# A change to a kernel

A Trainium2 kernel in raw Bass. Each change is traced through the code before it is run; then its result is given, and at the end why.

## The kernel

This version passes the check below. Parts that the changes do not touch are left out, as marked.

~~~python
import numpy as np
import concourse.bass as bass
from concourse import mybir
from contextlib import ExitStack, contextmanager
FP32, BF16, I32 = mybir.dt.float32, mybir.dt.bfloat16, mybir.dt.int32
FP32R = mybir.dt.float32r
ALU, ACT, AX = mybir.AluOpType, mybir.ActivationFunctionType, mybir.AxisListType
B, S, D = 8, 64, 512
T = B * S
P = 128
KC = D // P
M = 1601
MT = -(-M // P)
MP = MT * P
MLAST = M - (MT - 1) * P
HALF = [(0, 6), (6, MT - 6)]
# ... lines 17 to 47 left out
SQ = ["ident", "ones_d", "ones", "causal0", "causal1", "earlier", "rot"]
class Marks:
    def __init__(self):
        self.at, self.per = {}, {}
class Steps:
# ... lines 53 to 55 left out
    def load(self, key, name=None, by=16):
        self.count[key] = self.count.get(key, 0) + by
# ... lines 58 to 60 left out
    def step(self, name=None, by=1):
        return self.load(self.own_key, name, by)
    def same(self, name, other=None):
        self.new.at[name] = self.new.at[other] if other else (self.own_key, self.count[self.own_key], self.inside)
    def done(self, name, back=0):
        key, n, loop = self.marks.at.get(name, (self.own_key, 1, None))
        per, reps = self.marks.per.get((loop, key), (0, 1))
        if loop is None:
            return self.sems[key], n
        if loop == self.inside:
            assert n - per * back >= 0, (name, n, per)
            return self.sems[key], n - per * back + self.i * per
        return self.sems[key], n + per * (reps - 1)
    def last(self, *names, back=0):
        last = {}
        for name in names:
            key, n, _ = self.marks.at.get(name, (self.own_key, 1, None))
            if n >= last.get(key, (0, None))[0]:
# ... lines 79 to 81 left out
        self.new.at[name] = (key, self.count[key], loop)
    def own(self):
        n = self.count.get(self.own_key, 0)
        if self.inside is not None:
            n = n + self.i * self.marks.per.get((self.inside, self.own_key), (0, 1))[0]
        return self.sems[self.own_key], n
    @contextmanager
    def loop(self, eng, name, reps):
        before = dict(self.count)
# ... lines 91 to 94 left out
        for key, n in list(self.count.items()):
            per = n - before.get(key, 0)
# ... lines 97 to 104 left out
def build(nc, marks, new, t, stages=(1, 2, 3, 4, 5, 6)):
    ctx = ExitStack()
    with ctx:
# ... lines 108 to 113 left out
        X = sb("X", [P, KC, T])
        TS = [sb(f"T{k}", [P, KC, T]) for k in range(6)]
        ring = [sb(f"ring{s}", [P, KC, D]) for s in range(RING)]
        RA, RB, RC = (sb(n, [P, MT * D]) for n in ("RA", "RB", "RC"))
        n0 = HALF[0][1]
        CT = [RA[:, 0:KC * n0 * P].rearrange("p (c m) -> p c m", c=KC),
              RA[:, KC * n0 * P:KC * MP].rearrange("p (c m) -> p c m", c=KC)]
        CN = [RB[:, 0:n0 * D].rearrange("p (m d) -> p m d", d=D),
              RB[:, n0 * D:MT * D].rearrange("p (m d) -> p m d", d=D)]
# ... lines 123 to 127 left out
        C = {n: sq[:, k, :] for k, n in enumerate(SQ)}
# ... lines 129 to 131 left out
        kconv = sb("kconv", [P, KC, S])
        RN = sb("RN", [P, B, MT])
# ... lines 134 to 136 left out
        misc = sb("misc", [P, 512])
# ... lines 138 to 140 left out
        PTs = sb("PTs", [P, MT, P])
# ... lines 142 to 148 left out
        CL = [part("C_low0", "RA", 0, n0 * P), part("C_low1", "RA", n0 * P / D, HALF[1][1] * P)]
        CH = [part("C_high0", "T4", 0, n0 * P), part("C_high1", "T0", 0, HALF[1][1] * P)]
# ... lines 151 to 160 left out
        PS = ctx.enter_context(nc.psum_tensor("PS", [P, 8, 512], FP32))
# ... lines 162 to 189 left out
        slot, before, place = {}, {}, 0
        last = [None] * RING
        for name, tile in order:
# ... lines 193 to 199 left out
            else:
                slot[name] = OWN_SLOT.get(name, place % RING)
# ... lines 202 to 204 left out
        before_wk_high = before.get("s4.wo")
# ... lines 206 to 227 left out
        bank_reader = {}
        def linear_pe(pe, at, tag, terms, banks, outs, after=(), chunks=None):
            for due in at.last(*after):
                pe.wait_ge(*due)
            for n, oc in enumerate(outs):
                k = banks[n % len(banks)]
                if bank_reader.get(k):
# ... lines 235 to 255 left out
        def norm_var(pe, at, tag, squared):
            if bank_reader.get(6):
                pe.wait_ge(*at.done(bank_reader[6]))
            for c in range(KC):
                pe.wait_ge(*at.done(f"{tag}.square.{c}"))
                mm = pe.matmul(bank(6), C["ones_d"], squared[:, c, :], start=(c == 0), stop=(c == KC - 1))
            mm.then_inc(*at.step(f"{tag}.var"))
            bank_reader[6] = f"{tag}.root"
        def token_sums(pe, at, done, x, ready, cols):
            for c in range(KC):
                if c < len(ready):
                    pe.wait_ge(*at.done(ready[c]))
                for u in range(NTG):
                    mm = pe.matmul(PS[u * HD:(u + 1) * HD, 6, cols], C["ones_d"][:, 0:HD], x[:, c, u * P:(u + 1) * P],
                                   start=(c == 0), stop=(c == KC - 1))
            mm.then_inc(*at.step(done))
        def spread(k0):
            return PS[:, k0:k0 + NTG, 3 * P:4 * P]
        def by_group(a):
            return a.rearrange("p (u t) -> p u t", u=NTG)
        def spread_pe(pe, at, done, ready, x, k0):
            pe.wait_ge(*at.done(ready))
            for u in range(NTG):
                r = slice(u * HD, (u + 1) * HD)
                mm = pe.matmul(PS[:, k0 + u, 3 * P:4 * P], C["ident"][r, u * HD:u * HD + 1].broadcast_to([HD, P]), x[r, :], start=True, stop=True)
            mm.then_inc(*at.step(done))
        def norm_mean(pe, at, tag, x, after, k0=0):
            if bank_reader.get(6):
                pe.wait_ge(*at.done(bank_reader[6]))
            token_sums(pe, at, f"{tag}.mean", x, after, slice(0, P))
            for k in range(k0, k0 + NTG):
                if k != 6 and bank_reader.get(k):
# ... lines 288 to 292 left out
        def norm_scale(pe, at, tag, k0=0):
# ... lines 294 to 302 left out
        def norm_act(act, at, tag, eps, xc):
            act.activation(unread[:, :], C["ident"][:, 0:1], ACT.Sqrt).then_inc(*at.step())
# ... lines 305 to 308 left out
        def norm_centre(dve, at, tag, x, xc, k0=0):
# ... lines 310 to 312 left out
            for c in range(KC):
                dve.tensor_tensor(by_group(xc[:, c, :]), by_group(x[:, c, :]), spread(k0), ALU.subtract).then_inc(*at.step(f"{tag}.centred.{c}"))
        def norm_inverse(dve, at, tag):
            dve.wait_ge(*at.done(f"{tag}.root"))
            dve.reciprocal(RSTD, RSTD).then_inc(*at.step(f"{tag}.inverse"))
        def norm_apply(dve, at, tag, xc, y, w=None, b=None, k0=0):
            dve.wait_ge(*at.done(f"{tag}.scale"))
            for c in range(KC):
                if w:
                    op = dve.scalar_tensor_tensor(out=by_group(y[:, c, :]), in0=by_group(xc[:, c, :]), scalar=v(w, c), in1=spread(k0),
                                                    op0=ALU.mult, op1=ALU.mult)
                else:
                    op = dve.tensor_tensor(by_group(y[:, c, :]), by_group(xc[:, c, :]), spread(k0), ALU.mult)
# ... lines 326 to 330 left out
        def norm_dve(dve, at, tag, x, y, w=None, b=None, xc=None, k0=0):
# ... lines 332 to 334 left out
        def triple(pe, ps, high, w, c, oc, xh, xl, start, stop):
            a, b = high[:, c, oc * P:(oc + 1) * P], ring_part[slot[w]][:, c, oc * P:(oc + 1) * P]
            pe.matmul(ps, a, xh, start=start, stop=False)
            pe.matmul(ps, a, xl, start=False, stop=False)
            return pe.matmul(ps, b, xh, start=False, stop=stop)
        SL, SN, UP, RG, ZG = TS[0], TS[1], TS[2], TS[3], TS[4]
# ... lines 341 to 347 stand in the diff
        PAIRS = B // 2
        PBANK = (0, 1, 7, 0)
        GATES = (0, 2, 1)
# ... lines 351 to 357 stand in the diff
               for r in (RA, RB)]
        CN0 = RC[:, 0:MT * D].rearrange("p (m d) -> p m d", d=D)
        CN1 = [TS[k // 4][:, k % 4, :] for k in range(12, 24)] + [PR[:, 1, 0:D]]
        def cn(u, m):
            return CN1[m] if u else CN0[:, m, :]
        def pair(a, b):
# ... lines 364 to 367 left out
        def s1_pool(pool, at):
            def transposed(L, b, u, h):
                m0, n = HALF[h][0] * P, SCOLS[h][1][1]
                pool.dma_start(CT1[u][h][:, :, 0:n], t["ctxT"][b * 2 + u, :, :, m0:m0 + n])\
                    .then_inc(*at.load(f"ctxT_loaded{u}{h}", f"{L}.ct{h}.{u}.{b}"))
            def natural(L, b, u, h):
                m0, mt = HALF[h]
                if u == 0:
                    pool.dma_start(CN0[:, m0:m0 + mt - h, :], t["ctxN"][b * 2, :, m0:m0 + mt - h, :])\
                        .then_inc(*at.load(f"ctxN_loaded{u}{h}", f"{L}.cn{h}.{u}.{b}"))
                    if h:
                        pool.dma_start(CN0[0:MLAST, MT - 1, :], t["ctxN"][b * 2, 0:MLAST, MT - 1, :])\
# ... lines 380 to 385 left out
                if h:
                    pool.dma_start(CN1[MT - 1][0:MLAST, :], t["ctxN"][b * 2 + 1, 0:MLAST, MT - 1, :])\
                        .then_inc(*at.load(f"ctxN_loaded{u}{h}", f"{L}.cn{h}.{u}.{b}"))
            for x in (CN0[:, MT - 1, :], CN1[MT - 1], ss[:, M:MP]):
# ... lines 390 to 399 left out
            for it in range(3):
                L, N = f"s1.{it}", f"s1.{it + 1}"
                for b in range(PAIRS - 1):
# ... lines 403 to 411 left out
                for h in (0, 1):
                    pool.wait_ge(*at.done(f"{L}.U{h}.{PAIRS - 2}"))
                    for u in (0, 1):
                        natural(L, PAIRS - 1, u, h)
                if it == 2:
                    continue
                pool.wait_ge(*at.done(f"{L}.cn1.1.{PAIRS - 1}"))
                if it == 0:
                    pool.wait_ge(*at.done(f"s1.m{GATES[-1]}.stored"))
                for h in (0, 1):
                    pool.wait_ge(*at.done(f"{L}.S{h}.{PAIRS - 1}"))
                    transposed(N, 0, 1, h)
                for h in (0, 1):
                    pool.wait_ge(*at.done(f"{L}.U{h}.{PAIRS - 1}"))
# ... lines 426 to 432 left out
        def s1_pe(pe, at):
            def merged(j, kcs):
                g = GATES[j]
                for kc in kcs:
                    k = MBANK[j][kc]
                    if bank_reader.get(k):
# ... lines 439 to 449 left out
            def product(oc):
# ... lines 451 to 454 left out
                if bank_reader.get(k):
# ... lines 456 to 460 left out
            norm_mean(pe, at, "s1.ln", X, [], 2)
# ... lines 462 to 469 left out
            for it in range(3):
# ... lines 471 to 487 left out
                def transposes(b, h):
                    m0, mt = HALF[h]
# ... lines 490 to 492 left out
                    for k in (4, 5):
                        if bank_reader.get(k):
                            pe.wait_ge(*at.done(bank_reader[k]))
                        bank_reader[k] = f"{L}.st{h}.{b}"
                    for j in range(mt):
                        mm = pe.transpose(PS[:, 4 + j // 4, j % 4 * P:(j % 4 + 1) * P], ss[:, (m0 + j) * P:(m0 + j + 1) * P], C["ident"])
                    mm.then_inc(*at.step(f"{L}.T{h}.{b}"))
                def updates(b, h):
                    m0, mt = HALF[h]
                    pe.wait_ge(*at.done(f"{L}.ar{h}.{b}"))
                    for u in (0, 1):
                        pe.wait_ge(*at.done(f"{L}.cn{h}.{u}.{b}"))
                    if h == 0 and bank_reader.get(6):
                        pe.wait_ge(*at.done(bank_reader[6]))
                    for m in range(m0, m0 + mt):
                        for u in (0, 1):
# ... lines 509 to 521 stand in the diff
                        pe.wait_ge(*at.done(bank_reader[7]))
                    for c in range(KC):
                        mm = pe.transpose(PS[:, 7, c * P:(c + 1) * P], UN[:, c * P:(c + 1) * P], C["ident"])
                    mm.then_inc(*at.step(f"{L}.UT.{b}"))
                    bank_reader[7] = f"{L}.ut.{b}"
                if it:
                    pe.wait_ge(*at.done(f"{L}.G"))
                for oc in range(KC):
                    if bank_reader.get(oc):
# ... lines 531 to 542 left out
                def recurrent(k, between=None):
# ... lines 544 to 546 left out
                    for oc in range(KC):
                        if k == 1 and oc == 2:
                            turn(PAIRS - 1)
                        if oc == 1 and between:
                            between()
                        if first and bank_reader.get(banks + oc):
# ... lines 553 to 565 left out
                def ahead_of(b, between=None):
                    if b == PAIRS:
# ... lines 568 to 572 left out
                for b in range(PAIRS):
# ... lines 574 to 578 left out
                    elif it == 0 and b + 1 < PAIRS:
# ... lines 580 to 583 left out
                    elif it == 0:
# ... lines 585 to 588 left out
                        merged(2, (3,))
                        ahead_of(PAIRS)
                    else:
                        transposes(b, 0)
                        if b:
                            turn(b - 1)
# ... lines 595 to 601 stand in the diff
            def product_out(oc):
                act.wait_ge(*at.done(f"s1.G.{oc}"))
                act.activation(wt("s1.0.G")[:, oc, :], bank(PBANK[oc]), ACT.Copy, scale=v("slot_w", oc)).then_inc(*at.step(f"s1.G.{oc}.out"))
            def merged_out(j, kcs):
                g = GATES[j]
                for kc in kcs:
                    act.wait_ge(*at.done(f"s1.m{g}.{kc}"))
                    if j == 0:
                        act.wait_ge(*at.done("s1.0.qb.1"))
                    if j == 1:
                        act.wait_ge(*at.done(f"s1.m{GATES[0]}.stored"))
                    act.activation(SPARE[j][kc], bank(MBANK[j][kc]).rearrange("p (c k) -> p c k", c=KC), ACT.Copy,
                                   scale=v("in_w", kc)).then_inc(*at.step(f"s1.m{g}.{kc}.out"))
                    act.wait_ge(*at.own())
                    act.dma_start(scratch[1 + g][:, kc, :].rearrange("p (c k) -> p c k", c=KC), SPARE[j][kc])\
                        .then_inc(*at.load(f"merged_stored{g}", f"s1.m{g}.stored"))
            def q_out(L, oc):
                act.wait_ge(*at.done(f"{L}.q.{oc}"))
                act.activation(SN[:, oc, :], bank(oc), ACT.Copy, scale=inws[:, oc:oc + 1]).then_inc(*at.step(f"{L}.q.{oc}.out"))
            def squares(b, h):
                m0, mt = HALF[h]
                act.wait_ge(*at.done(f"s1.0.cn{h}.0.{b}"))
                for m in range(m0, m0 + mt):
                    act.activation(unused[m % 2], cn(0, m), ACT.Square, accum_out=ssq[:, 0, m:m + 1]).then_inc(*at.step(f"s1.0.ssq.{b}"))
                    act.wait_ge(sems["scalar_done"], at.count["scalar_done"] - 1)
            def root(b):
                act.wait_ge(*at.done(f"s1.0.msq.{b}"))
                act.activation(ssq, ssq, ACT.Sqrt).then_inc(*at.step(f"s1.0.root.{b}"))
            act.activation(unread[:, :], C["ident"][:, 0:1], ACT.Sqrt).then_inc(*at.step())
            for c in range(KC):
# ... lines 632 to 639 left out
            for it in range(3):
                L = f"s1.{it}"
                if it:
                    act.activation(unread[:, :], C["ident"][:, 0:1], ACT.Sqrt).then_inc(*at.step())
# ... lines 644 to 650 left out
                if it:
                    act.wait_ge(*at.done(f"s1.{it - 1}.qb.{PAIRS - 1}"))
# ... lines 653 to 655 left out
                def scores_out(b, h):
                    m0, mt = HALF[h]
# ... lines 658 to 667 left out
                def exps(b, h):
                    m0, mt = HALF[h]
                    x = A_[:, m0:m0 + mt, :]
# ... lines 671 to 686 left out
                    root(0)
                scores_out(0, 0)
                scores_out(0, 1)
                for b in range(PAIRS):
                    if it == 0 and b:
# ... lines 692 to 704 stand in the diff
                    exps(b, 1)
                    if it == 0 and b == 0:
                        merged_out(0, range(KC))
                    if b + 1 < PAIRS:
                        scores_out(b + 1, 0)
                        scores_out(b + 1, 1)
                    if it == 0 and b == 1:
                        merged_out(1, (1, 2, 3))
                    if it == 0 and b == 2:
                        merged_out(2, (0, 1))
                    if b == PAIRS - 2:
# ... lines 716 to 720 left out
                updates_out(PAIRS - 1)
# ... lines 722 to 754 left out
        def diagonals_act(act, at, which):
            act.wait_ge(*at.done("s2.response"))
            for n in which:
# ... lines 758 to 760 left out
                for j in range(g * LAGS, (g + 1) * LAGS):
                    act.activation(diag(c, j), C["ident"], ACT.Copy, scale=kconv[:, c, j:j + 1]).then_inc(*at.step(f"s2.diag.{c}.{g}"))
        def response_dve(dve, at):
            dve.wait_ge(*at.done("s2.powers"))
            dve.tensor_reduce(kconv[:, :, :].rearrange("p c j -> p j c"), pw, AX.X, ALU.add).then_inc(*at.step())
            dve.wait_ge(*at.own())
            dve.tensor_tensor(kconv[:, :, 0:1], kconv[:, :, 0:1], vec[:, VAT["D"]:VAT["D"] + 4].unsqueeze(2), ALU.add).then_inc(*at.step("s2.response"))
            dve.wait_ge(*at.own())
        def s1_dve(dve, at):
            dve.tensor_tensor(bsum[:, :], vec[:, VAT["bih"]:VAT["bih"] + 12], vec[:, VAT["bhh"]:VAT["bhh"] + 12], ALU.add)\
                .then_inc(*at.step("s1.bsum"))
            dve.tensor_scalar(inws[:, :], vec[:, VAT["in_w"]:VAT["in_w"] + 4], D ** -0.5, None, ALU.mult)\
                .then_inc(*at.step("s1.inws"))
            norm_dve(dve, at, "s1.ln", X, SL, xc=SN, k0=2)
            def squares(b, h):
                m0, mt = HALF[h]
                dve.wait_ge(*at.done(f"s1.0.cn{h}.1.{b}"))
                for m in range(m0, m0 + mt):
                    dve.wait_ge(*at.own())
                    dve.scalar_tensor_tensor(out=unused[2], in0=cn(1, m), scalar=1.0, in1=cn(1, m), op0=ALU.mult, op1=ALU.mult,
                                             accum_out=ssq[:, 1, m:m + 1]).then_inc(*at.step())
            def inverse_rms(b):
                dve.wait_ge(*at.done(f"s1.0.ssq.{b}"))
                dve.wait_ge(*at.own())
                dve.tensor_scalar(ssq, ssq, 1.0 / D, 1e-6, ALU.mult, ALU.add).then_inc(*at.step(f"s1.0.msq.{b}"))
                dve.wait_ge(*at.done(f"s1.0.root.{b}"))
                dve.reciprocal(RN[:, 2 * b:2 * b + 2, :], ssq).then_inc(*at.step())
                dve.wait_ge(*at.own())
            def grouped(a):
                return a.rearrange("p m (u k) -> p (m u) k", u=2)
            def scale_of(b, h):
                m0, mt = HALF[h]
                return RN[:, 2 * b:2 * b + 2, m0:m0 + mt].rearrange("p u m -> p m u").unsqueeze(3).broadcast_to([P, mt, 2, S])
            def spread(a, mt):
                return a[:, 0:2 * mt].unsqueeze(2).broadcast_to([P, 2 * mt, S])
            for it in range(3):
                L = f"s1.{it}"
                dve.wait_ge(*at.done(f"{L}.rms.root"))
                dve.reciprocal(rstd[:, :], rstd[:, :]).then_inc(*at.step())
                dve.wait_ge(*at.own())
                def slots(b):
# ... lines 802 to 805 left out
                    dve.tensor_tensor(QP, pair(SN, b), rstd[:, b * P:(b + 1) * P].unsqueeze(1).broadcast_to([P, KC, P]), ALU.mult)\
                        .then_inc(*at.step(f"{L}.qb.{b}"))
                def shifted(b, h):
                    m0, mt = HALF[h]
                    x, mx = A_[:, m0:m0 + mt, :], stat[h]
                    dve.wait_ge(*at.done(f"{L}.T{h}.{b}"))
                    dve.tensor_tensor(x.rearrange("p m (u k) -> p m u k", u=2),
                                      PS[:, 4:6, :].rearrange("p a n -> p (a n)")[:, 0:mt * P].rearrange("p (m u k) -> p m u k", u=2, k=S),
                                      scale_of(b, h), ALU.mult).then_inc(*at.step(f"{L}.st{h}.{b}"))
                    dve.wait_ge(*at.own())
                    dve.tensor_reduce(mx[:, 0:2 * mt], grouped(x), AX.X, ALU.max).then_inc(*at.step())
                    dve.wait_ge(*at.own())
                    dve.tensor_tensor(grouped(x), grouped(x), spread(mx, mt), ALU.subtract).then_inc(*at.step(f"{L}.sub{h}.{b}"))
                def below_maxima(b, h):
                    m0, mt = HALF[h]
                    x, mx = A_[:, m0:m0 + mt, :], stat[h]
                    raw = PS[:, 4:6, :].rearrange("p a n -> p (a n)")[:, 0:mt * P].rearrange("p (g k) -> p g k", k=S)
                    dve.wait_ge(*at.done(f"{L}.T{h}.{b}"))
                    dve.tensor_reduce(mx[:, 0:2 * mt], raw, AX.X, ALU.max).then_inc(*at.step())
                    dve.wait_ge(*at.own())
                    dve.tensor_tensor(grouped(x), raw, spread(mx, mt), ALU.subtract).then_inc(*at.step(f"{L}.st{h}.{b}"))
                def scaled(b, h):
                    m0, mt = HALF[h]
                    y = A_[:, m0:m0 + mt, :].rearrange("p m (u k) -> p m u k", u=2)
                    dve.wait_ge(*at.own())
                    dve.tensor_tensor(y, y, scale_of(b, h), ALU.mult).then_inc(*at.step(f"{L}.sub{h}.{b}"))
                def weights(b, h):
                    m0, mt = HALF[h]
                    x, sm = A_[:, m0:m0 + mt, :], stat[2 + h]
                    dve.wait_ge(*at.done(f"{L}.exp{h}.{b}"))
                    dve.tensor_reduce(sm[:, 0:2 * mt], grouped(x), AX.X, ALU.add).then_inc(*at.step())
                    dve.wait_ge(*at.own())
                    dve.reciprocal(sm[:, 0:2 * mt], sm[:, 0:2 * mt]).then_inc(*at.step())
                    dve.wait_ge(*at.own())
                    if h:
                        if it == 0 and b == 0:
# ... lines 842 to 858 stand in the diff
                    if b:
                        dve.wait_ge(*at.done(f"{L}.UT.{b - 1}"))
                    dve.tensor_scalar(UN, bank(6), rden, None, ALU.mult).then_inc(*at.step(f"{L}.un.{b}"))
                def low(k):
                    w = f"{L}.{GRU[k][0]}"
                    dve.wait_ge(*at.done(w + ".high"))
# ... lines 865 to 873 left out
                    below_maxima(0, 0)
                    below_maxima(0, 1)
                for b in range(PAIRS):
                    for h in (0, 1):
                        if it == 0:
# ... lines 879 to 884 stand in the diff
                        slots(b + 2)
                    if b == PAIRS - 2:
                        if it == 0:
                            dve.wait_ge(*at.done(f"s1.m{GATES[1]}.stored"))
                        for c in range(KC):
# ... lines 890 to 892 left out
                    if b + 1 < PAIRS:
# ... lines 894 to 901 left out
                normalise(PAIRS - 1)
# ... lines 903 to 907 left out
                for c in range(KC):
                    dve.wait_ge(*at.done(f"{L}.gh.{c}"))
                    dve.wait_ge(*at.done(f"{L}.r.{c}.out"))
                    dve.scalar_tensor_tensor(out=UP[:, c, :], in0=bank(4 + c), scalar=v("bhh", 8 + c), in1=RG[:, c, :],
                                             op0=ALU.add, op1=ALU.mult).then_inc(*at.step(f"{L}.gh.{c}.out"))
# ... lines 913 to 921 left out
                for c in range(KC):
                    dve.wait_ge(*at.done(f"{L}.n.{c}"))
                    dve.tensor_tensor(RG[:, c, :], SL[:, c, :], UP[:, c, :], ALU.subtract).then_inc(*at.step())
                    if it == 2:
                        dve.tensor_tensor(X[:, c, :], X[:, c, :], UP[:, c, :], ALU.add).then_inc(*at.step())
                for c in range(KC):
                    dve.wait_ge(*at.done(f"{L}.z.{c}.out"))
                    dve.wait_ge(*at.own())
                    dve.tensor_tensor(RG[:, c, :], RG[:, c, :], ZG[:, c, :], ALU.mult).then_inc(*at.step())
                    dve.wait_ge(*at.own())
                    if it == 2:
                        dve.tensor_tensor(X[:, c, :], X[:, c, :], RG[:, c, :], ALU.add).then_inc(*at.step(f"x1.{c}"))
# ... lines 934 to 939 left out
        def expert_pe(pe, at, tag, w, ahead=None, between=None, turned={}):
# ... lines 941 to 953 left out
            def output(s, k):
                pe.wait_ge(*at.done(w(k) + ".low"))
                for oc in range(KC):
                    if s == 0 and bank_reader.get(4 + oc):
# ... lines 958 to 976 left out
        def expert_high(act, at, w, k, ahead=None):
# ... lines 978 to 987 left out
        def expert_act(act, at, tag, w, func, bias, raw, made, ahead=None, w_ahead=None, between=None):
# ... lines 989 to 1012 left out
        def expert_dve(dve, at, tag, w, raw, made, between=None):
# ... lines 1014 to 1038 left out
        def s2_pool(pool, at):
            pool.wait_ge(*at.done("s2.decay"))
            pool.tensor_tensor(pw[:, 0], abc[:, 1], abc[:, 2], ALU.mult).then_inc(*at.step())
            for j in range(1, S):
                pool.wait_ge(*at.own())
                pool.tensor_tensor(pw[:, j], pw[:, j - 1], abc[:, 0], ALU.mult).then_inc(*at.step("s2.powers"))
            expert_low(pool, at, FFN, 0)
        def s2_pe(pe, at):
            norm_mean(pe, at, "s2.ln", X, chunk_steps("x1.") if 1 in stages else ["x"])
            norm_squares(pe, at, "s2.ln", TS[5])
            for k in range(4, 8):
                if k != 6 and bank_reader.get(k):
# ... lines 1051 to 1055 left out
            for c in CONV_PE:
                if bank_reader.get(c):
# ... lines 1058 to 1089 left out
        def s2_dve(dve, at):
            if 1 not in stages:
                response_dve(dve, at)
            norm_centre(dve, at, "s2.ln", X, R2)
            norm_inverse(dve, at, "s2.ln")
            dve.wait_ge(*at.own())
            dve.tensor_tensor(RSTD2, RSTD, RSTD, ALU.mult).then_inc(*at.step())
            dve.wait_ge(*at.own())
            dve.tensor_tensor(RSTD2, RSTD2, PS[:, 6, P:2 * P], ALU.mult).then_inc(*at.step("s2.ln1.var"))
            dve.wait_ge(*at.done("s2.ln1.root"))
            dve.reciprocal(RSTD2, RSTD2).then_inc(*at.step())
            dve.wait_ge(*at.own())
            dve.tensor_tensor(RSTD2, RSTD2, RSTD, ALU.mult).then_inc(*at.step("s2.ln1.inverse"))
            norm_apply(dve, at, "s2.ln1", R2, N2, "ln_w", "ln_b")
            for c, b0, b1 in dve_shares:
                dve.tensor_scalar(Y2[:, c, b0 * S:b1 * S], N2[:, c, b0 * S:b1 * S], kconv[:, c, 0:1], None, ALU.mult).then_inc(*at.step("s2.conv"))
            for j in range(1, S):
                for c, b0, b1 in dve_shares:
                    dve.wait_ge(sems["vector_done"], at.count["vector_done"] - len(dve_shares) + 1)
                    dve.scalar_tensor_tensor(out=y[:, c, b0:b1, j:S], in0=xn[:, c, b0:b1, 0:S - j], scalar=kconv[:, c, j:j + 1],
                                                 in1=y[:, c, b0:b1, j:S], op0=ALU.mult, op1=ALU.add).then_inc(*at.step("s2.conv"))
# ... lines 1111 to 1120 left out
            for c in range(KC):
                dve.tensor_tensor(X[:, c, :], X[:, c, :], R2[:, c, :], ALU.add).then_inc(*at.step())
            expert_dve(dve, at, "s2.ffn", FFN, TS[3], 1)
            for c in range(KC):
                dve.wait_ge(*at.done(f"s2.ffn.y{c}"))
                dve.wait_ge(*at.own())
                dve.scalar_tensor_tensor(out=X[:, c, :], in0=bank(4 + c), scalar=v("ffn2_b", c), in1=X[:, c, :],
# ... lines 1128 to 1139 left out
        def scores_pe(pe, at, tag, Q, K, bp):
            if bp:
                pe.wait_ge(*at.done(f"{tag}.raw{bp - 1}"))
            else:
                for k in range(G):
                    if bank_reader.get(k):
# ... lines 1146 to 1155 left out
        def values_of(pe, at, tag, V, bp):
            for g in range(KC):
# ... lines 1158 to 1160 left out
                if bank_reader.get(k):
                    pe.wait_ge(*at.done(bank_reader[k]))
                for a in range(G):
                    mm = pe.transpose(PS[:, k, a * P:(a + 1) * P], probs[bp % 2][:, G * a + g, :], C["ident"])
                mm.then_inc(*at.step(f"{tag}.T{bp}.{g}"))
                bank_reader[k] = f"{tag}.T{bp}.{g}.out"
            if bank_reader.get(7):
# ... lines 1168 to 1190 left out
        def attn_dve(dve, at, tag, O, mask, values):
            def maxima(bp):
# ... lines 1193 to 1197 left out
                if mask:
# ... lines 1199 to 1201 left out
                    dve.tensor_reduce(m, x, AX.X, ALU.max).then_inc(*at.step())
# ... lines 1203 to 1205 left out
                dve.tensor_reduce(m.rearrange("p (a g) -> p a g", a=G), ps, AX.X, ALU.max).then_inc(*at.step())
# ... lines 1207 to 1210 left out
            def normalise(bp):
                x, sm = raw5[bp % 2], sums[bp % 2]
                dve.wait_ge(*at.done(f"{tag}.exp{bp}"))
                dve.tensor_reduce(sm, x, AX.X, ALU.add).then_inc(*at.step())
                dve.wait_ge(*at.own())
                dve.reciprocal(sm, sm).then_inc(*at.step())
# ... lines 1217 to 1221 left out
                for u in (0, 1):
                    r = slice(u * S, (u + 1) * S)
                    dve.tensor_tensor(probs[bp % 2][r, :, r], x[r, :, :], sm[r, :].unsqueeze(2).broadcast_to([S, H, S]), ALU.mult).then_inc(*at.step(f"{tag}.p{bp}"))
# ... lines 1225 to 1238 left out
        def values_pe(pe, at, tag, w, x, banks, tts=range(T // P)):
            for tt in tts:
                k = banks[tt % len(banks)]
                if bank_reader.get(k):
# ... lines 1243 to 1251 left out
        def values_dve(dve, at, tag, V, bias, banks, tts=range(T // P)):
# ... lines 1253 to 1269 left out
        def gate_pe(pe, at, tag, x, w, ready, k):
            if bank_reader.get(k):
# ... lines 1272 to 1278 left out
        def gate_turn_pe(pe, at, tag, k):
            pe.wait_ge(*at.done(f"{tag}.sums.out"))
            pe.transpose(PS[:, k, P:2 * P], MEAN, C["ident"]).then_inc(*at.step(f"{tag}.logits"))
# ... lines 1282 to 1290 left out
        def gate_dve(dve, at, tag, bias, k):
# ... lines 1292 to 1295 left out
            dve.tensor_reduce(gst[:, 0:4], ga, AX.X, ALU.max).then_inc(*at.step())
# ... lines 1297 to 1299 left out
            dve.tensor_reduce(gst[:, 4:8], ga, AX.X, ALU.add).then_inc(*at.step())
            dve.wait_ge(*at.own())
            dve.reciprocal(gst[:, 4:8], gst[:, 4:8]).then_inc(*at.step())
            dve.wait_ge(*at.own())
            dve.tensor_tensor(ga, ga, bc(gst[:, 4:8]), ALU.mult).then_inc(*at.step(f"{tag}.probs"))
# ... lines 1305 to 1312 left out
        def linear3_pe(pe, at, tag, w, banks):
            pe.wait_ge(*at.done(w + ".low"))
            for oc in range(KC):
                if bank_reader.get(banks[oc]):
# ... lines 1317 to 1343 left out
        def s3_pe(pe, at):
            norm_mean(pe, at, "s3.ln", X, chunk_steps("s2.ffn.y", ".out") if 2 in stages else ["x"])
            norm_squares(pe, at, "s3.ln", TS[5])
            bank_reader.update({k: "s3.ln.centred.3" for k in range(KC)})
            for k in (4, 5, 7):
                if bank_reader.get(k):
# ... lines 1350 to 1352 left out
            for oc in range(KC):
                if bank_reader.get(oc):
# ... lines 1355 to 1389 left out
            def gates_turned():
                pe.wait_ge(*at.done("s3.moe0.h1.3.out"))
                pe.wait_ge(*at.done("s3.g.probs"))
                for tt in range(4):
                    mm = pe.transpose(PS[0:E_, 3, tt * P:(tt + 1) * P], ga[:, tt, :], C["ident"])
# ... lines 1395 to 1428 left out
        def s3_dve(dve, at):
# ... lines 1430 to 1433 left out
            norm_centre(dve, at, "s3.ln", X, TS[0])
            norm_inverse(dve, at, "s3.ln")
            dve.wait_ge(*at.done("s3.ln.scale"))
            for c in range(KC):
                dve.tensor_tensor(by_group(TS[0][:, c, :]), by_group(TS[0][:, c, :]), spread(4), ALU.mult).then_inc(*at.step(f"s3.ln.done.{c}"))
# ... lines 1439 to 1458 left out
            for i in range(E_):
# ... lines 1460 to 1463 left out
                for c in range(KC):
# ... lines 1465 to 1467 left out
                    dve.scalar_tensor_tensor(out=to[:, c, :], in0=bank(4 + c), scalar=v("b2", 4 * i + c), in1=PB[:, i, :],
                                             op0=ALU.add, op1=ALU.mult).then_inc(*at.step(f"{L}.y{c}.out"))
# ... lines 1470 to 1479 left out
            for c in range(KC):
                dve.tensor_tensor(X[:, c, :], X[:, c, :], acc[:, c, :], ALU.add).then_inc(*at.step(f"x3.{c}"))
            at.same("x3")
        KT = RC[:, 0:KC * MP].rearrange("p (g m) -> p g m", g=KC)
        VT = RB[:, 0:MT * D].rearrange("p (m d) -> p m d", d=D)
# ... lines 1485 to 1493 left out
        TG = [(k, min(4, MT - k)) for k in range(0, MT, 4)]
# ... lines 1495 to 1502 left out
        M1 = (M - HALF[1][0] * P + 1) // 2 * 2
        KCOLS = [[(0, n0 * S), (n0 * S, n0 * P)], [(0, HALF[1][1] * S), (HALF[1][1] * S, M1)]]
        def s4_pool(pool, at):
# ... lines 1506 to 1508 left out
            for b in range(B):
                N, L = f"s4.{b}", f"s4.{b - 1}"
                m0, mt = HALF[0]
# ... lines 1512 to 1520 left out
                m0, mt = HALF[1]
# ... lines 1522 to 1524 left out
        def s4_pe(pe, at):
            norm_pe(pe, at, "s4.ln", X, chunk_steps("x3.") if 3 in stages else ["x"])
# ... lines 1527 to 1550 left out
            def vals(b, h, js):
                N = f"s4.{b}"
                m0, mt = HALF[h]
                for j in js:
                    if j >= 2:
                        pe.wait_ge(*at.done(f"{N}.V{h}.{j - 2}.out"))
                    elif h:
                        pe.wait_ge(*at.done(f"{N}.V0.{HALF[0][1] - 2 + j}.out"))
# ... lines 1559 to 1584 left out
            def transposes(b, g, k, q):
# ... lines 1586 to 1591 left out
                else:
                    free = f"{N}.t{s - 3}.out" if s >= 3 else f"{N}.V1.{HALF[1][1] - 1}.out"
                    for due in at.last(free, *([f"{N}.p{g}.{q}"] if k == 0 else [])):
                        pe.wait_ge(*due)
                for j in range(n):
                    mm = pe.transpose(PS[:, TBANK[s % 3], j * P:(j + 1) * P], prob[2 * (g % 2) + q][:, (m0 + j) * P:(m0 + j + 1) * P], C["ident"])
                mm.then_inc(*at.step(f"{N}.t{s}"))
            def values(b, g, k):
# ... lines 1600 to 1606 left out
                for j in range(n):
                    for q in (0, 1):
                        f = (2 * g + q) * S
                        mm = pe.matmul(PS[q * S:(q + 1) * S, 6, 0:P], VT[:, m0 + j, f:f + S], turned[(s + q) % 4][:, j, :],
                                       start=(m0 + j == 0), stop=(m0 + j == MT - 1))
                mm.then_inc(*at.step(f"{N}.v{g}.{k}"))
            keys(0, 0)
            for b in range(B):
                vals(b, 0, range(HALF[0][1]))
# ... lines 1616 to 1620 left out
                vals(b, 1, range(4, HALF[1][1]))
# ... lines 1622 to 1652 left out
        def s4_act(act, at):
# ... lines 1654 to 1662 left out
            def keys_out(b, h):
                N = f"s4.{b}"
                m0, mt = HALF[h]
# ... lines 1666 to 1693 left out
        def s4_dve(dve, at):
# ... lines 1695 to 1699 left out
            dve.tensor_scalar(maskneg[:, :], keep, -NEG, NEG, ALU.mult, ALU.add).then_inc(*at.step())
            dve.tensor_reduce(flag, keep, AX.X, ALU.max).then_inc(*at.step("s4.flag"))
            norm_dve(dve, at, "s4.ln", X, N4, xc=N4)
# ... lines 1703 to 1717 left out
            def normalise(b, g, q):
                x, sm = prob[2 * (g % 2) + q], total4[g % 2][q]
                dve.wait_ge(*at.done(f"s4.{b}.exp{g}.{q}"))
                dve.reciprocal(sm, sm).then_inc(*at.step())
                dve.wait_ge(*at.own())
                dve.tensor_scalar(x, x, sm, flag, ALU.mult, ALU.mult).then_inc(*at.step(f"s4.{b}.p{g}.{q}"))
            def values_in(b, h, js):
                N = f"s4.{b}"
                m0, mt = HALF[h]
# ... lines 1727 to 1742 left out
            for b in range(B):
# ... lines 1744 to 1746 left out
                values_in(b, 0, range(HALF[0][1]))
# ... lines 1748 to 1756 left out
                values_in(b, 1, range(6, HALF[1][1]))
# ... lines 1758 to 1773 left out
            for c in range(KC):
                dve.wait_ge(*at.done(f"s4.wo_.{c}"))
                dve.scalar_tensor_tensor(out=X[:, c, :], in0=bank(c), scalar=v("bo4", c), in1=X[:, c, :],
# ... lines 1777 to 1780 left out
        def rotate_pe(pe, at, tag, x, of, cs, k0):
            for c in cs:
                pe.wait_ge(*at.done(f"{of}.{c}.out"))
                if bank_reader.get(k0 + c):
                    pe.wait_ge(*at.done(bank_reader[k0 + c]))
                pe.matmul(bank(k0 + c), C["rot"], x[:, c, :], start=True, stop=True).then_inc(*at.step(f"{tag}.{c}"))
                bank_reader[k0 + c] = f"{tag}.{c}.out"
        def rotate_dve(dve, at, tag, x, tmp, banks):
            for c in range(KC):
                dve.wait_ge(*at.done(f"{tag}.{c}"))
                dve.tensor_tensor(tmp[:, c, :], bank(banks[c]), trig[:, 1, :], ALU.mult).then_inc(*at.step(f"{tag}.{c}.out"))
                dve.tensor_tensor(x[:, c, :], x[:, c, :], trig[:, 0, :], ALU.mult).then_inc(*at.step())
# ... lines 1793 to 1801 left out
        def s5_pe(pe, at):
            norm_pe(pe, at, "s5.ln", X, chunk_steps("s4.wo_.", ".out") if 4 in stages else ["x"])
# ... lines 1804 to 1977 left out
        def s6_dve(dve, at):
# ... lines 1979 to 1986 left out
            dve.tensor_reduce(gst[:, 0:4], ga, AX.X, ALU.max).then_inc(*at.step())
# ... lines 1988 to 1990 left out
            dve.scalar_tensor_tensor(out=val, in0=val, scalar=-128.0, in1=iota_e, op0=ALU.mult, op1=ALU.add).then_inc(*at.step())
            dve.wait_ge(*at.own())
            dve.tensor_reduce(idx6, val, AX.X, ALU.min).then_inc(*at.step())
# ... lines 1994 to 2001 left out
            dve.tensor_scalar(slot6, idx6, float(CAP), 128.0 * CAP, ALU.mult, ALU.add).then_inc(*at.step())
            dve.wait_ge(*at.own())
            dve.wait_ge(*at.done("s6.pos"))
            dve.tensor_tensor(val, POS6, oh, ALU.mult).then_inc(*at.step("s6.pos.out"))
            dve.wait_ge(*at.own())
            dve.tensor_reduce(pos6, val, AX.X, ALU.add).then_inc(*at.step())
            dve.wait_ge(*at.own())
            dve.tensor_scalar(over6, pos6, float(CAP), 16384.0, ALU.is_ge, ALU.mult).then_inc(*at.step())
# ... lines 2010 to 2016 left out
            dve.tensor_reduce(gst[:, 4:8], ga, AX.X, ALU.add).then_inc(*at.step())
            dve.wait_ge(*at.own())
            dve.reciprocal(gate6, gst[:, 4:8]).then_inc(*at.step())
            dve.wait_ge(*at.own())
            for tt in range(4):
                dve.tensor_scalar(SELG[:, tt, :], SELR[:, tt, :].bitcast(FP32), gate6[:, tt:tt + 1], None, ALU.mult).then_inc(*at.step("s6.selg"))
# ... lines 2023 to 2025 left out
            def add_part(j):
                for dc in range(KC):
# ... lines 2028 to 2030 left out
                    dve.tensor_tensor(X[:, dc, :], X[:, dc, :], bank(5 + (4 + 4 * j + dc) % 3), ALU.add).then_inc(*at.step(f"s6.part{j}.{dc}.out"))
# ... lines 2032 to 2043 left out
        def _(sync):
# ... lines 2045 to 2080 left out
            for c in range(KC):
                sync.wait_ge(*at.done(f"s6.part{E_ // 2 - 1}.{c}.out"))
                sync.dma_start(t["out"][:, c, :], X[:, c, :]).then_inc(*at.load("out_stored", "stored"))
# ... lines 2084 to 2095 left out
        def _(act):
            at = Steps(sems, "scalar_done", marks, new)
            act.wait_ge(*at.done("x"))
            act.activation(rstd[:, 2 * P:2 * P + 1], C["ident"][:, 0:1], ACT.Copy).then_inc(*at.step(by=AHEAD))
# ... lines 2100 to 2103 left out
        def _(pe):
# ... lines 2105 to 2107 left out
            pe.matmul(bank(7, 1), C["ident"], C["ident"][:, 0:1], start=True, stop=True).then_inc(*at.step(by=AHEAD))
# ... lines 2109 to 2112 left out
        def _(dve):
            at = Steps(sems, "vector_done", marks, new)
            dve.wait_ge(*at.done("x"))
            dve.tensor_copy(idb[:, :], C["ident"]).then_inc(*at.step("idb", AHEAD))
# ... lines 2117 to 2188 left out
~~~

## The check

Each version is built for the chip and then run in the instruction-level simulator with its race detector on. The run must end, and the outputs must be finite and agree with the reference within bounds. A version can fail by a data race, a semaphore race, a deadlock, NaN or inf, wrong values, a read of memory that it has not written, or a refusal by the build. The simulator fills memory that was never written with NaN and refuses most reads of bytes that still belong to an earlier tile.

## Change 1, to the kernel above

~~~diff
--- before.py
+++ after.py
@@ -341,7 +341,6 @@
         ss = PR[:, 0, :]
         A_ = PTs[:, :, :]
         UN = PR[:, 1, 2 * D:3 * D]
-        asum = [kconv[:, :, :].rearrange("p c s -> p (c s)")[:, h * P:(h + 1) * P] for h in (0, 1)]
         stat = [misc[:, 16 * k:16 * k + 16] for k in range(4)]
         ssq = misc[:, 128:160].rearrange("p (u m) -> p u m", u=2)[:, :, 0:MT]
         rden = misc[:, 160:161]
@@ -351,7 +350,6 @@
         GRU = [("whh0", "r", 0, True, False), ("whh2", "gh", 4, True, True), ("wih0", "r", 0, False, True),
                ("wih2", "gx", 0, True, True), ("whh1", "z", 4, True, False), ("wih1", "z", 4, False, True)]
         SCOLS = [[(0, n0 * S), (n0 * S, n0 * P)], [(0, HALF[1][1] * S), (HALF[1][1] * S, M - n0 * P)]]
-        DBANK = [1] * (PAIRS - 1) + [5]
         MBANK = [(7, 4, 5, 7), (4, 5, 7, 4), (4, 5, 0, 7)]
         QP = PR[:, 1, D:2 * D].rearrange("p (c k) -> p c k", c=KC)
         CT1 = [[r[:, 0:KC * n0 * P].rearrange("p (c m) -> p c m", c=KC), r[:, KC * n0 * P:KC * MP].rearrange("p (c m) -> p c m", c=KC)]
@@ -509,13 +507,16 @@
                             mm = pe.matmul(PS[u * S:(u + 1) * S, 6, :], A_[:, m, u * S:(u + 1) * S], cn(u, m), start=(m == 0), stop=(m == MT - 1))
                     mm.then_inc(*at.step(f"{L}.U{h}.{b}"))
                     bank_reader[6] = f"{L}.un.{b}"
-                def totals(b):
-                    k = DBANK[b]
-                    pe.wait_ge(*at.done(bank_reader[k]))
-                    for h in (0, 1):
-                        mm = pe.matmul(PS[:, k, 448:449], asum[h], C["ones"][:, 0:1], start=(h == 0), stop=(h == 1))
-                    mm.then_inc(*at.step(f"{L}.den.{b}"))
-                    bank_reader[k] = f"{L}.rd.{b}"
+                def totals(b, h):
+                    m0, mt = HALF[h]
+                    if h == 0 and bank_reader.get(7):
+                        pe.wait_ge(*at.done(bank_reader[7]))
+                    for m in range(m0, m0 + mt):
+                        for u in (0, 1):
+                            mm = pe.matmul(PS[u * S:(u + 1) * S, 7, 0:1], A_[:, m, u * S:(u + 1) * S], ssq[:, u, m:m + 1],
+                                           start=(m == 0), stop=(m == MT - 1))
+                    mm.then_inc(*at.step(f"{L}.den{h}.{b}"))
+                    bank_reader[7] = f"{L}.rd.{b}"
                 def turn(b):
                     pe.wait_ge(*at.done(f"{L}.un.{b}"))
                     if bank_reader.get(7):
@@ -595,7 +596,7 @@
                         ahead_of(b + 1, lambda: transposes(b, 1))
                     for h in (0, 1):
                         updates(b, h)
-                    totals(b)
+                        totals(b, h)
                 for k in range(1, len(GRU)):
                     recurrent(k)
         def s1_act(act, at):
@@ -692,13 +693,13 @@
                         squares(b, 0)
                     if b:
                         updates_out(b - 1)
+                    if it == 0 and b == 1:
+                        merged_out(1, (0,))
                     if it == 0 and b == PAIRS - 1:
                         merged_out(2, (2,))
                     if it == 0 and b:
                         squares(b, 1)
                         root(b)
-                    if it == 0 and b == 1:
-                        merged_out(1, (0,))
                     if it == 0 and b == PAIRS - 1:
                         merged_out(2, (3,))
                     exps(b, 0)
@@ -842,17 +843,17 @@
                             dve.wait_ge(*at.done("consts"))
                         dve.tensor_scalar(sm[:, 2 * mt - 2:2 * mt], sm[:, 2 * mt - 2:2 * mt], row("in_last", 1), None, ALU.mult).then_inc(*at.step())
                         dve.wait_ge(*at.own())
-                    dve.tensor_tensor(grouped(x), grouped(x), spread(sm, mt), ALU.mult).then_inc(*at.step())
+                    sm2 = sm[:, 0:2 * mt].rearrange("p (m u) -> p m u", u=2)
+                    dve.tensor_tensor(sm2, sm2, RN[:, 2 * b:2 * b + 2, m0:m0 + mt].rearrange("p u m -> p m u"), ALU.mult).then_inc(*at.step())
                     dve.wait_ge(*at.own())
-                    if b and h == 0:
-                        dve.wait_ge(*at.done(f"{L}.den.{b - 1}"))
-                    dve.tensor_reduce(asum[h], x.rearrange("p m k -> p k m"), AX.X, ALU.add).then_inc(*at.step())
+                    dve.tensor_tensor(grouped(x), grouped(x), spread(sm, mt), ALU.mult).then_inc(*at.step(f"{L}.ar{h}.{b}"))
+                def roots_again(b):
                     dve.wait_ge(*at.own())
-                    y = x.rearrange("p m (u k) -> p m u k", u=2)
-                    dve.tensor_tensor(y, y, scale_of(b, h), ALU.mult).then_inc(*at.step(f"{L}.ar{h}.{b}"))
+                    dve.reciprocal(ssq, RN[:, 2 * b:2 * b + 2, :]).then_inc(*at.step())
+                    dve.wait_ge(*at.own())
                 def normalise(b):
-                    dve.wait_ge(*at.done(f"{L}.den.{b}"))
-                    dve.tensor_scalar(rden, PS[:, DBANK[b], 448:449], 1e-6, None, ALU.add).then_inc(*at.step(f"{L}.rd.{b}"))
+                    dve.wait_ge(*at.done(f"{L}.den1.{b}"))
+                    dve.tensor_scalar(rden, PS[:, 7, 0:1], 1e-6, None, ALU.add).then_inc(*at.step(f"{L}.rd.{b}"))
                     dve.wait_ge(*at.own())
                     dve.reciprocal(rden, rden).then_inc(*at.step())
                     dve.wait_ge(*at.own())
@@ -879,6 +880,8 @@
                             scaled(b, h)
                         else:
                             shifted(b, h)
+                    if it:
+                        roots_again(b)
                     weights(b, 0)
                     weights(b, 1)
                     if b + 2 < PAIRS:
~~~

### Trace

1. Hunks in order.
   - `asum` (views of `kconv`) goes.
   - `DBANK` goes, and with it denominator column 448 of banks 1 and 5.
   - PE `totals(b, h)` now writes `PS[..., 7, 0:1]` from `A_` and `ssq`, steps `den{h}.{b}`, and sets `bank_reader[7] = rd.{b}`.
   - `totals` moves inside the `h` loop.
   - ACT `merged_out(1, (0,))` moves ahead of `squares(1, 1)` and `root(1)`.
   - DVE `weights` multiplies the reciprocal sums by `RN` and scales `A_` once. `roots_again` writes `ssq`. `normalise` waits `den1.{b}` and reads bank 7.
   - The loop calls `roots_again(b)` when `it` is nonzero.

2. Arithmetic. The old denominator summed the attention A over m, and the update used A*RN. Now `A_` holds A*RN, and the matmul multiplies by `ssq`, the root, where RN = 1/root. The product is A again. The sums have shape [P, 2*mt], laid out (m u). `sm2` is [P, mt, 2], and the RN slice rearranged to "p m u" is [P, 6, 2] for h=0 and [P, 7, 2] for h=1. `in_last` still masks the last tile before `sm2`. The values agree.

3. Accumulation. For u=0 the output is on partitions 0-63 and for u=1 on 64-127, so the two groups lie in different quadrants of bank 7. The Trainium skill's PSUM page makes the zero region the bank times the written quadrants, so the `start` at m=0 of u=1 does not clear the bits of u=0. Between `totals(b, 0)` and `totals(b, 1)` only `updates(b, 1)` runs, on bank 6. The groups stay intact.

4. Bank 7 against its readers. `totals(b, 0)` waits on `bank_reader[7]`, then names `rd.{b}`. `turn(b)` waits `un.{b}` and that reader before overwriting the bank. DVE reads column 0 after `den1.{b}`, the last PE write there. Does `totals(b, 1)` need its own wait? DVE cannot start `rd.{b}` before `den1.{b}`, so it does not.

5. Could the bank 7 wait close a cycle? At b=0 its reader may be the output of merged matrix 0, kc 3. ACT issues `merged_out(0, range(KC))` after `exps(0, 1)`, which needs only scores and DVE work from before `updates(0, 1)`. At b=1 the reader may be kc 2 of j=1, drained after `exps(1, 1)`. No printed cycle appears. The moved `merged_out(1, (0,))` still follows `updates_out(0)` and sits earlier than it did, so PE gets that bank back sooner. The matching PE lines are left out.

6. Operands. `ssq` is a view of `misc`, the same tensor as `stat` and `rden`, and `ssq[:, u, m:m + 1]` is a [P, 1] moving operand in SBUF. `ssq` spans columns 128 to 159, `rden` is column 160, and `stat` fills 0 to 63, so none of them overlap. Padding rows of tile 12 carry zero weight and the root of about 1e-6, which is finite. The declared dtypes are left out.

7. Lifetime of `ssq`. There is one copy for all pairs. In the old code it was dead once `dve.reciprocal(RN[...], ssq)` had read it. Now PE reads it in `totals(b, h)`, after `updates(b, h)`. Who writes it next in iteration 0? ACT `squares(b + 1, 0)` does, through `accum_out=ssq[:, 0, m:m + 1]` for m = 0..5. Its only wait before the first write is `act.wait_ge(*at.done(f"s1.0.cn{h}.0.{b}"))`.

8. What the load completion implies, for the last pair, where the pool lines are printed: `pool.wait_ge(*at.done(f"{L}.U{h}.{PAIRS - 2}"))`, then `natural(L, PAIRS - 1, u, h)`. With PAIRS = 4 and h = 0, the pool waits `U0.2` and loads pair 3, then ACT sees `cn0.0.3`. On PE, `U0.2` is stepped by the last matmul of `updates(2, 0)`. The 12 matmuls of `totals(2, 0)` come after that and step `den0.2`, one count later on the tensor semaphore. The chain therefore proves `updates(2, 0)` finished and says nothing about `totals(2, 0)`, which reads `ssq[:, 0, 0:6]`.

9. Does ACT meet a later PE mark before `squares(3, 0)`? In the b = 2 trip it runs `exps(2, 1)`, then `scores_out(3, 0)` and `scores_out(3, 1)`, then `merged_out(2, (0, 1))`. The scores of pair 3 come from `ahead_of(b + 1, ...)`, issued before `updates(2, 0)`. The PE loop prints nothing after `totals(b, h)` in a trip. The merged products for this drain are on lines left out; the printed order on ACT, drained before `squares(3, 0)` and `updates_out(2)`, fits a place ahead of the updates. Lines 716 to 720 are left out too. `updates_out(b - 1)` would prove `UT.2`, and through `un.2` also `den1.2`, but it stands after `squares(b, 0)`.

10. Is the gap the same at other trips? For b = 1, `squares(1, 0)` waits `cn0.0.1` against `totals(0, 0)`. The pool waits for that pair are on lines left out, so step 8 carries the case. `squares(b, 1)` follows `updates_out(b - 1)`, whose body is left out. If that waits on `UT`, those writes are ordered, and so is `root`.

11. DVE writes. `squares(b + 1, 0)` on DVE has the same single load wait, `cn0.1`. Whether `normalise(b)`, with its `den1.{b}` wait, comes first is on lines 894 to 901, left out. In iterations 1 and 2, `roots_again(b)` rewrites all of `ssq`, and `totals(b - 1, 1)` is covered if `normalise(b - 1)` ran earlier, also on left-out lines. For its own readers, `ar{h}.{b}` is stepped after `roots_again`, so PE sees the new roots.

12. Could the time of the load order the accesses in practice? The pair 3 load takes microseconds while the 12 one-column matmuls are short, so values would probably be right. That is no ordering, and the race detector looks for one. PE, after `U0.2`, reads bytes that ACT overwrites with only `U0.2` behind it.

13. Weighing. Arithmetic, bank 7 and shapes hold. The fault met first is the unordered pair on `ssq[:, 0, 0:6]`: the PE read in `totals(b - 1, 0)` against the ACT write in `squares(b, 0)`, in the first iteration. Only a wait on a left-out line could close it. The forecast is a data race in SBUF.

Verdict before the run: it fails with a data race (chance of passing: 17 in 100).

### Result

The version failed with a data race.

~~~text
RaceCondition: Single-core race (core 0)
WRITE(misc) without proper synchronization with prior op READ(misc) which is PE instruction #183, but this WRITE is only synchronized with PE instructions through #182.
Prior Instruction I-3865 :  PE Matmult wait:S[scalar_done]>=142 out=[dt.float32@PS_set+3584:[[4096, 64], [1, 1]]] in=[dt.float32@misc_set+128:[[512, 128], [1, 1]], dt.float32@PTs_set:[[1664, 128], [1, 64]]] start_tensor_calc=True stop_tensor_calc=False tile_size=(128, 64) tile_position=(0, 0) 
Current Instruction I-1029 : ACT Activation wait:S[ctxN_loaded00]>=32 out=[dt.bfloat16@unused_73_set:[[1536, 128], [1, 512]], dt.float32@misc_set+128:[[512, 128], [1, 1]]] in=[dt.float32@RC_set:[[6656, 128], [1, 512]], 0, 1, 0] func=ActivationFunctionType.Square  update:S[scalar_done]++1
~~~

## Trying a fix

Steps 7 and 8 found it, and step 10's trip is the one reported. `S[ctxN_loaded00]>=32` is `squares(1, 0)` on ACT; PE #183, reading `misc_set+128` into bank 7, is `totals(0, 0)`. DVE `squares` needs the same `den1` wait, which covers both halves.

~~~diff
--- before.py
+++ after.py
@@ -622,4 +622,6 @@
             def squares(b, h):
                 m0, mt = HALF[h]
+                if b and h == 0:
+                    act.wait_ge(*at.done(f"s1.0.den1.{b - 1}"))
                 act.wait_ge(*at.done(f"s1.0.cn{h}.0.{b}"))
                 for m in range(m0, m0 + mt):
@@ -776,4 +778,6 @@
             def squares(b, h):
                 m0, mt = HALF[h]
+                if b and h == 0:
+                    dve.wait_ge(*at.done(f"s1.0.den1.{b - 1}"))
                 dve.wait_ge(*at.done(f"s1.0.cn{h}.1.{b}"))
                 for m in range(m0, m0 + mt):
~~~

`den1.{b - 1}` ends both `totals` of the previous pair, so neither engine can overwrite a root still being read; `h == 1` follows on the same engine. The new risk is a deadlock: the printed needs of `den1` (weights, loads, the bank 7 reader) lie ahead of `squares(b, 0)`. `roots_again` rests on `normalise(b - 1)`, likely on lines 894 to 901. The moved `merged_out(1, (0,))` is unproven past this point. A pass is likely. Chance of passing: 77 in 100.

The patched version passed the check.

The run confirms that the two waits pass the check with the new denominator kept; it was not run on a chip. The patch cures the reported race but adds more order than needed: `squares(b, 0)` writes six columns that `totals(b - 1, 0)` reads, so `den0` would do for that half. Half 1 and `root` still need `den1`, which on ACT `updates_out(b - 1)` may already carry; its body is left out. That DVE "needs" its wait is unproven, since `normalise(b - 1)`, on left-out lines, may already supply it.

## Why change 1 failed

A wait on a semaphore orders a write only behind the reads that come no later than the step it waits for. A load that was itself released by `U0` carries that step and no later step of PE. The pool lines for pair 1 are left out, but the message shows the same order: PE is synchronised through #182, and #183 is the first matmul of `totals(0, 0)`.

Before the change PE read `asum`, and DVE waited `{L}.den.{b - 1}` before rewriting it. The change drops that wait and gives none to the writers of `ssq`.

The Trainium skill's architecture page calls unsynchronised access by independent engines a real hazard. A late PE would read the new pair's sums as roots, giving wrong denominators; load latency may hide this in a given run (not run).

The trace in hindsight. The forecast was right, and steps 7 and 8 decided it. Recounting gives the same 6 x 2 = 12 matmuls, with `den0` one count after `U0`. The trace argued pair 3 because those pool lines are printed; the message reports the gap at pair 1, which settles the doubt in step 10 for ACT's half 0. Step 6's "the root of about 1e-6" holds only if read as the square root of the padding's `msq`: with zeroed padding, which rests on left-out lines, `msq` is 1e-6 and the root about 1e-3, which is finite. Steps 9 and 11 rest partly on left-out lines: the body of `updates_out`, and the place of `normalise(b)` on DVE. Neither run settles the DVE case, because the patched version adds both waits together.

To carry over. When a change makes another engine read a scratch buffer later than before, list every next writer of that buffer and check that a wait before it, directly or through another engine, carries the new reader's last step that reads the bytes it writes; an earlier step on that engine is not enough.
